# A change to a kernel

A Trainium2 kernel in raw Bass. Each change is traced through the code before it is run; then its result is given, and at the end why.

## The inputs

The reference program's inputs, by name, type and shape:

~~~text
x: float32 [128, 128, 256]
ctx_1024: float32 [128, 128, 256]
mask_1x1xSxS2_ik0: int32 [1, 1, 128, 128]
g_xattn: float32 [1]
g_ffn: float32 [1]
L0_xattn_Wv: float32 [256, 256]
L0_xattn_bv: float32 [256]
L0_xattn_Wk: float32 [256, 256]
L0_xattn_bk: float32 [256]
L0_xattn_Wq: float32 [256, 256]
L0_xattn_bq: float32 [256]
L0_xattn_Wo: float32 [256, 256]
L0_xattn_bo: float32 [256]
L0_ffn_weight: float32 [256, 256]
L0_ffn_aux_weight1: float32 [256, 256]
L0_ffn_aux_weight2: float32 [256, 256]
L0_ffn_bias: float32 [256]
~~~

## The kernel

This version passes the check below. Parts that the changes do not touch are left out, as marked.

~~~python
from contextlib import ExitStack
import concourse.bass as bass
from concourse import mybir
F32 = mybir.dt.float32
F32R = mybir.dt.float32r
I32 = mybir.dt.int32
ACT = mybir.ActivationFunctionType
ALU = mybir.AluOpType
AX = mybir.AxisListType
P = 128
E = 256
KT = E // P
H = 16
D = E // H
# ... lines 15 to 21 stand in the diff
X_RING = 7
Y_RING = 4
EPS = 1e-5
FAR = 2.0 ** 100
def gated_xattn_block(nc, x, ctx, mask, g_xattn, g_ffn, Wv, bv, Wk, bk, Wq, bq, Wo, bo,
                      W1, W2, W3, b_ffn, out):
    NP = x.shape[0] // PAIR
    NB = NP * PAIR
    LAST = NP + 4
    x_v = x.rearrange("(p b) s e -> s p b e", b=PAIR)
    ctx_v = ctx.rearrange("(p b) s e -> s p b e", b=PAIR)
    out_v = out.rearrange("(p b) s e -> s p b e", b=PAIR)
    with ExitStack() as stack:
        def sb(name, shape, dt=F32):
            return stack.enter_context(nc.sbuf_tensor(name, shape, dt))
        def psum(name, shape):
            return stack.enter_context(nc.psum_tensor(name, shape, F32))
        def sem(name):
# ... lines 40 to 46 stand in the diff
        bq_c, bk_c, bv_c = (sb(n, [P, KT]) for n in ("bq_c", "bk_c", "bv_c"))
        parity, one_row = sb("parity", [P, 2]), sb("one_row", [P, 2])
        q_scale = sb("q_scale", [P, 2])
        q_bias, k_bias = sb("q_bias", [P, KT, 2]), sb("k_bias", [P, KT, 2])
        bv_wide = sb("bv_wide", [P, KT, P])
        bo_raw, bf_raw, bo_g = sb("bo_raw", [1, E]), sb("bf_raw", [1, E]), sb("bo_g", [1, E])
        b_low = sb("b_low", [1, 2, E], F32R)
# ... lines 54 to 61 stand in the diff
        xn, yn = sb("xn", [P, PAIR, E]), sb("yn", [P, PAIR, E])
        xT, cT, yT, aT = (sb(n, [P, 2, KT, TOK], F32R) for n in ("xT", "cT", "yT", "aT"))
# ... lines 64 to 70 stand in the diff
        a_rows, den_wide, a_norm = (sb(n, [P, KT * TOK]) for n in ("a_rows", "den_wide", "a_norm"))
        den, den_r = sb("den", [P, 32]), sb("den_r", [P, 32])
# ... lines 73 to 86 stand in the diff
        ctx_landed = [sem(f"ctx_landed{i}") for i in range(2)]
        y_stored = [sem(f"y_stored{i}") for i in range(Y_RING)]
        sa_landed, a_landed, den_landed, r_landed, wide_landed = (sem(n) for n in (
            "sa_landed", "a_landed", "den_landed", "r_landed", "wide_landed"))
        (cT_done, cT_high, cT_ready, xT_done, xT_high, xT_ready, yT_done, yT_high, yT_ready, k_done, k_ready, q_done,
         q_ready, v_done, v_ready, o_done, y_ready, f_done, th_ready, res_ready, stat1_ready, stat2_ready, recip_ready,
         a_norm_ready, aT_high, aT_ready) = (sem(n) for n in (
             "cT_done", "cT_high", "cT_ready", "xT_done", "xT_high", "xT_ready", "yT_done", "yT_high", "yT_ready", "k_done",
# ... lines 95 to 111 stand in the diff
                eng.wait_ge(semaphore, value)
        def is_pair(p):
            return 0 <= p < NP
        def is_batch(i):
            return 0 <= i < NB
        def flat(a):
            return a.rearrange("p a b -> p (a b)")
        def heads_of(slot):
            return [(j, (slot // 2) * 2 * G + 2 * j + slot % 2) for j in range(G)]
        mask_landed, setup_split = sem("mask_landed"), sem("setup_split")
        @block.sync
        def _(sp):
            def load_weight(dst, src, landed):
                sp.dma_start(dst[:], src.rearrange("(k p) n -> p k n", p=P)).then_inc(landed, 16)
            def load_column(dst, src, landed):
                sp.dma_start(dst[:], src.rearrange("(k p) -> p k", p=P), allow_slow_non_contiguous=True).then_inc(landed, 16)
# ... lines 128 to 130 left out
            def load_ctx(p):
                wait(sp, cT_done, p - 1)
                sp.dma_start(ctx_in[p % 2][:], ctx_v[:, p]).then_inc(ctx_landed[p % 2], 16)
            def load_first():
# ... lines 135 to 142 left out
                for j, src in enumerate((g_xattn, g_ffn)):
                    sp.dma_start(gates[:, j:j + 1], src.rearrange("(a n) -> a n", a=1).to_broadcast([P, 1])).then_inc(mask_landed, 16)
# ... lines 145 to 148 left out
            def load_later():
                for dst, src in ((w2_s, W2), (w3_s, W3), (w1_s, W1)):
                    load_weight(dst, src, later_landed)
                for m in range(KT):
                    for a in range(2):
                        sp.dma_start(wo_raw[a * 64:(a + 1) * 64, m, :], wo_rows(Wo, m)[a]).then_inc(later_landed, 16)
                        sp.dma_start(bv_c[a * 64:(a + 1) * 64, m:m + 1],
                                     bv.rearrange("(m j a d) -> m a j d", m=KT, a=2, d=D)[m, a].unsqueeze(2),
                                     allow_slow_non_contiguous=True).then_inc(bias_landed, 16)
# ... lines 158 to 163 stand in the diff
                sp.dma_start(b_rows[1:2, :, :].bitcast(F32), b_low[:].bitcast(F32)).then_inc(later_landed, 16)
            def write_reciprocals(p):
                sp.wait_ge(recip_ready, p + 1)
                wait(sp, wide_landed, 16 * p)
                sp.dma_start(scratch_r, den_r[:]).then_inc(r_landed, 16)
            def read_wide(p):
                sp.wait_ge(r_landed, 16 * (p + 1))
                wait(sp, a_norm_ready, p)
                sp.dma_start(den_wide[:], scratch_r.unsqueeze(1).to_broadcast([2 * G, D, KT * TOK])).then_inc(wide_landed, 16)
            def write_a(p):
                sp.wait_ge(a_ready, 2 * p + 2)
                wait(sp, a_landed, 16 * p)
                wait(sp, den_landed, 16 * p)
                sp.dma_start(scratch_a.rearrange("a r c -> r a c"),
                             a_den[p % 2][:].rearrange("p a m n q -> p a (m n q)")).then_inc(sa_landed, 16)
            def read_den(p):
                sp.wait_ge(sa_landed, 16 * (p + 1))
                wait(sp, recip_ready, p)
                rows = scratch_a.rearrange("a (j r) c -> (a j) r c", j=G)
                sp.dma_start(den[:], rows[:, D, :]).then_inc(den_landed, 16)
            def read_a(p):
                wait(sp, a_norm_ready, p)
                rows = scratch_a.rearrange("a (j r) c -> (a j) r c", j=G)
                sp.dma_start(a_rows[:], rows[:, 0:D, :]).then_inc(a_landed, 16)
            def store(p):
                sp.wait_ge(res_ready, p + 1)
# ... lines 190 to 204 stand in the diff
                    read_wide(t - 2)
                if is_pair(t + 4):
                    load_x(t + 4)
            for i in range(Y_RING):
# ... lines 209 to 236 stand in the diff
                normalise(0, xn, x_in[p % X_RING], xn_ready)
            def normalise_y(p):
                wait(pool, yT_done, p)
# ... lines 240 to 248 stand in the diff
                pool.wait_ge(wide_landed, 16 * (p + 1))
                wait(pool, aT_high, p)
                nc.gpsimd.tensor_tensor(a_norm[:], a_rows[:], den_wide[:], ALU.mult).then_inc(a_norm_ready, 1)
            def low_of_a(p):
                pool.wait_ge(aT_high, p + 1)
                wait(pool, o_done, p)
                nc.gpsimd.tensor_tensor(flat(aT[:, 1]), a_norm[:], flat(aT[:, 0]), ALU.subtract).then_inc(aT_ready, 1)
# ... lines 256 to 260 left out
            nc.gpsimd.memset(b_rows[:].rearrange("p a b -> p (a b)").bitcast(F32), 0.0).then_inc(consts_ready, 1)
            for i in range(2):
                nc.gpsimd.memset(neg_max[i][:].rearrange("p a b -> p (a b)"), 0.0).then_inc(consts_ready, 1)
# ... lines 264 to 266 left out
            for i in range(2):
                nc.gpsimd.memset(v_ones[i][:].rearrange("p a b c -> p (a b c)"), 1.0).then_inc(consts_ready, 1)
            for t in range(LAST + 1):
                if is_pair(t + 2) or is_pair(t - 4):
                    if is_pair(t + 2):
                        pool.wait_ge(stat1_ready, t + 3)
# ... lines 273 to 292 stand in the diff
            TERMS = [(k, a, b) for k in range(KT) for a, b in PARTS]
            def transposes(dst, src):
                for k in range(KT):
                    for b in range(PAIR):
                        last = nc.tensor.transpose(dst[:, k * TOK + b * P:k * TOK + (b + 1) * P], src[:, b, k * P:(k + 1) * P], ident[:])
                return last
            def project_T(dst, w, src):
                for m in range(KT):
                    for n, (k, a, b) in enumerate(TERMS):
                        last = nc.tensor.matmul(dst[:, m * TOK:(m + 1) * TOK], w[:, a, k, m * P:(m + 1) * P], src[:, b, k, :],
                                                start=(n == 0), stop=(n == len(TERMS) - 1))
                return last
            def project(dst, src, w, bias=None):
                for i in range(PAIR):
                    o = dst[:, i * E:(i + 1) * E]
                    if bias is not None:
                        nc.tensor.matmul(o, ones_wide[:], bias, start=True, stop=False)
                    for n, (k, a, b) in enumerate(TERMS):
                        last = nc.tensor.matmul(o, src[:, a, k, i * P:(i + 1) * P], w[:, b, k, :],
# ... lines 312 to 363 stand in the diff
                    last = nc.tensor.transpose(ps_x[:, s, :], flat(neg_max[i % 2][:])[:, first:first + P], ident[:])
                last.then_inc(max_turned, 1)
            def scores_T(i):
# ... lines 367 to 382 stand in the diff
                        last = nc.tensor.matmul(ps_x[j * ROWS:(j + 1) * ROWS, s, :], v_ones[p % 2][:, n, h, :],
                                                probs[i % 2][:, j, s, :], start=True, stop=True, tile_position=(0, j * ROWS))
                last.then_inc(pv_done, 1)
            x_flat = ps_x[:].rearrange("p a b -> p (a b)")
            def turn_weight(w):
                for k in range(KT):
                    for j in range(KT):
                        last = nc.tensor.transpose(x_flat[:, j * E + k * P:j * E + (k + 1) * P], w[:, k, j * P:(j + 1) * P], ident[:])
                last.then_inc(setup_pe, 1)
            def multiply(w_T, rhs):
                for m in range(KT):
                    for k in range(KT):
                        last = nc.tensor.matmul(x_flat[:, m * E:(m + 1) * E], w_T[:, k, m * P:(m + 1) * P], rhs[:, k, :],
                                                start=(k == 0), stop=(k == KT - 1))
                last.then_inc(setup_pe, 1)
# ... lines 398 to 404 stand in the diff
                    turn_weight(w2_s)
                if stage == 2:
                    pe.wait_ge(setup_dve, W2_T)
                    multiply(wT_s, w3_s)
                if stage == 3:
                    pe.wait_ge(setup_dve, W23)
                    turn_weight(w1_s)
                if stage == 4:
                    pe.wait_ge(setup_dve, W1_T)
                    multiply(wT_s, w23_s)
                if stage == 5:
                    pe.wait_ge(setup_dve, W123)
                    pe.wait_ge(consts_ready, ONES)
                    o = x_flat[:, 0:E]
                    nc.tensor.matmul(o, ones_row[:], bo_raw[:], start=True, stop=False)
                    for k in range(KT):
                        last = nc.tensor.matmul(o, bv_wide[:, k, :], wo_raw[:, k, :], start=False, stop=(k == KT - 1))
                    last.then_inc(setup_pe, 1)
            pe.wait_ge(consts_ready, IDENT)
            turn_ctx(0)
            pe.wait_ge(setup_dve, SETUP_K)
            make_k(0)
            turn_x(0)
# ... lines 428 to 450 stand in the diff
                            setup(4)
                            setup(5)
                            pe.wait_ge(setup_dve, OUT_BIAS)
                    if is_batch(i - 1):
# ... lines 455 to 463 stand in the diff
                        if is_pair(t - 3):
                            make_o(t - 3)
# ... lines 466 to 478 stand in the diff
                act.wait_ge(done, count)
                wait(act, free, freed)
                nc.scalar.activation(flat(dst[:, 0]), src, ACT.Copy).then_inc(ready, 1)
            def high_of_ctx(p):
                wait(act, k_done, p)
                high(cT, ps_m[BANK["cT"]][:], cT_done, p + 1, v_done, p, cT_high)
# ... lines 485 to 490 left out
            def spread(dst, src, scale, bias, ready):
                for m in range(KT):
                    for a in range(2):
                        last = nc.scalar.activation(dst[:, :, 2 * m + a, :], src[:, m * TOK:(m + 1) * TOK].rearrange("p (n q) -> p n q", q=P),
                                                    ACT.Identity, bias=bias[:, m, a:a + 1], scale=scale[:, a:a + 1])
                last.then_inc(ready, 1)
            def spread_k(p):
                act.wait_ge(k_done, p + 1)
                wait(act, t_done, 2 * (p - 1))
                spread(k_aug[p % 2], ps_m[BANK["k"]], parity, k_bias, k_ready)
            def spread_q(p):
                act.wait_ge(q_done, p + 1)
                wait(act, t_done, 2 * (p - 1))
                spread(q_aug[p % 2], ps_m[BANK["q"]], q_scale, q_bias, q_ready)
            def keep_v(p):
                act.wait_ge(v_done, p + 1)
                wait(act, pv_done, 2 * (p - 1))
                nc.scalar.activation(v_ones[p % 2][:].rearrange("p n h c -> p (n h) c")[:, :, 0:D],
# ... lines 509 to 524 stand in the diff
                wait(act, sa_landed, 16 * (p - 1))
                nc.scalar.activation(a_den[p % 2][:, :, :, n, :].rearrange("p a m q -> p m a q"),
                                     ps_x[:].rearrange("p (m a) q -> p m a q", a=2), ACT.Copy).then_inc(a_ready, 1)
            def tanh(p):
                act.wait_ge(f_done, p + 1)
                wait(act, res_ready, p)
                nc.scalar.activation(flat(th[:]), ps_m[BANK["f"]][:], ACT.Tanh).then_inc(th_ready, 1)
            act.wait_ge(mask_landed, MASKED)
            nc.scalar.activation(tgates[:], gates[:], ACT.Tanh).then_inc(setup_act, 1)
            high_of_ctx(0)
            high_of_x(0)
            act.wait_ge(setup_dve, Q_SCALE)
            spread_k(0)
            spread_q(0)
# ... lines 539 to 544 stand in the diff
                        high_of_a(t - 3)
# ... lines 546 to 568 stand in the diff
                nc.vector.tensor_copy(flat(dst[:, 0]), flat(src[:])).then_inc(setup_split, 1)
            def rest(dst, src, count):
                dve.wait_ge(setup_split, count)
                return nc.vector.tensor_tensor(flat(dst[:, 1]), flat(src[:]), flat(dst[:, 0]), ALU.subtract)
            def setup_spreads():
                dve.wait_ge(consts_ready, IDENT)
# ... lines 575 to 577 left out
                nc.vector.tensor_reduce(one_row[:, 1:2], columns[:, 0, :], AX.X, ALU.add).then_inc(setup_dve, 1)
                dve.wait_ge(setup_dve, SPREADS)
                dve.wait_ge(first_landed, FIRST)
                nc.vector.tensor_scalar(q_scale[:], parity[:], float(D) ** -0.5, None, ALU.mult).then_inc(setup_split, 1)
                wide = [P, KT, 2]
                nc.vector.tensor_tensor(k_bias[:], bk_c[:].unsqueeze(2).to_broadcast(wide), parity[:].unsqueeze(1).to_broadcast(wide),
                                        ALU.mult).then_inc(setup_split, 1)
                dve.wait_ge(setup_split, 2)
                nc.vector.tensor_tensor(k_bias[:], k_bias[:], one_row[:].unsqueeze(1).to_broadcast(wide), ALU.add)
                nc.vector.tensor_tensor(q_bias[:], bq_c[:].unsqueeze(2).to_broadcast(wide), q_scale[:].unsqueeze(1).to_broadcast(wide),
                                        ALU.mult).then_inc(setup_dve, 1)
            def setup_weights():
                for n, (dst, src) in enumerate(((wk_s, wk_raw), (wq_s, wq_raw), (wv_s, wv_raw))):
                    split(dst, src)
# ... lines 592 to 597 stand in the diff
                if stage == 0:
                    nc.vector.tensor_copy(far_T[:], ps_x[:, 0, :]).then_inc(setup_dve, 1)
                if 1 <= stage <= 4:
                    dst = (wT_s, w23_s, wT_s, w123_s)[stage - 1]
                    if stage == 4:
                        dve.wait_ge(bias_landed, 16 * 2 * KT)
                        nc.vector.tensor_copy(bv_wide[:], bv_c[:].unsqueeze(2).to_broadcast([P, KT, P]))
                    nc.vector.tensor_copy(flat(dst[:]), flat(ps_x[:])).then_inc(setup_dve, 1)
                if stage == 5:
                    dve.wait_ge(setup_act, 1)
                    nc.vector.tensor_scalar(flat(wo_g[:]), flat(wo_raw[:]), tgates[:, 0:1], None, ALU.mult)
                    nc.vector.tensor_scalar(bo_g[:], ps_x[0:1].rearrange("p a b -> p (a b)")[:, 0:E], tgates[0:1, 0:1], None,
                                            ALU.mult).then_inc(setup_dve, 1)
            def setup_later():
                dve.wait_ge(setup_dve, OUT_BIAS)
                nc.vector.tensor_copy(b_rows[0:1, 0, :], bo_g[:])
                nc.vector.tensor_copy(b_rows[0:1, 1, :], bf_raw[:]).then_inc(setup_dve, 1)
                dve.wait_ge(setup_dve, HIGH_ROWS)
                nc.vector.tensor_tensor(b_low[:, 0, :], bo_g[:], b_rows[0:1, 0, :], ALU.subtract)
                nc.vector.tensor_tensor(b_low[:, 1, :], bf_raw[:], b_rows[0:1, 1, :], ALU.subtract).then_inc(setup_dve, 1)
                for n, (dst, src) in enumerate(((wo_s, wo_g), (wf_s, w123_s))):
                    split(dst, src)
                    last = rest(dst, src, 6 + n)
                last.then_inc(setup_dve, 1)
# ... lines 622 to 624 left out
            def low_of_ctx(p):
                low(cT, ps_m[BANK["cT"]][:], cT_high, p + 1, cT_ready)
            def low_of_x(p):
                low(xT, ps_m[BANK["xT"]][:], xT_high, p + 1, xT_ready)
            def low_of_y(p):
                low(yT, ps_m[BANK["yT"]][:], yT_high, p + 1, yT_ready)
            steps = [0]
            def moments(which, src, ready):
                for i in range(PAIR):
                    last = nc.vector.bn_stats(stat6[:, which, i, :], src[:, i, :])
                last.then_inc(dve_step, 1)
                steps[0] += 1
                dve.wait_ge(dve_step, steps[0])
                for i in range(PAIR):
                    last = nc.vector.bn_aggr(stat2[:, which, i, :], stat6[:, which, i, :])
# ... lines 640 to 670 stand in the diff
                wait(dve, r_landed, 16 * p)
                nc.vector.reciprocal(den_r[:], den[:]).then_inc(recip_ready, 1)
            def finish(p):
                dve.wait_ge(th_ready, p + 1)
                tile = flat(y[p % Y_RING][:])
                nc.vector.scalar_tensor_tensor(tile, flat(th[:]), tgates[:, 1:2], tile, ALU.mult, ALU.add).then_inc(res_ready, 1)
# ... lines 677 to 680 left out
            low_of_ctx(0)
            low_of_x(0)
            setup_mask()
            moments_of_x(1)
            dve.wait_ge(consts_ready, MAX_ZEROS)
# ... lines 686 to 729 stand in the diff
def kernel(**inputs):
    import numpy as np
    import concourse.bacc as bacc
# ... lines 733 to 744 left out
~~~

## The check

Each version is built for the chip and then run in the instruction-level simulator with its race detector on. The run must end, and the outputs must be finite and agree with the reference within bounds. A version can fail by a data race, a semaphore race, a deadlock, NaN or inf, wrong values, a read of memory that it has not written, or a refusal by the build. The simulator fills memory that was never written with NaN and refuses most reads of bytes that still belong to an earlier tile.

## Change 1, to the kernel above

~~~diff
--- before.py
+++ after.py
@@ -15,7 +15,7 @@
 G = 4
 ROWS = 2 * D
 SLOTS = H // G
-HALF = G // 2
+SB = G - 1
 PAIR = 2
 TOK = PAIR * P
 SPAN = P + D
@@ -40,7 +40,7 @@
             return stack.enter_context(nc.semaphore(name))
         ident = sb("ident", [P, P])
         mask_i = sb("mask_i", [P, P], I32)
-        far, far_T = sb("far", [P, P]), sb("far_T", [P, P])
+        far, far_T, ident_r = (sb(n, [P, P], F32R) for n in ("far", "far_T", "ident_r"))
         wq_raw, wk_raw, wv_raw, wo_raw = (sb(n, [P, KT, E]) for n in ("wq_raw", "wk_raw", "wv_raw", "wo_raw"))
         w1_s, w2_s, w3_s = (sb(n, [P, KT, E]) for n in ("w1_s", "w2_s", "w3_s"))
         wq_s, wk_s, wv_s, wo_s, wf_s = (sb(n, [P, 2, KT, E], F32R) for n in ("wq_s", "wk_s", "wv_s", "wo_s", "wf_s"))
@@ -54,8 +54,7 @@
         b_rows = sb("b_rows", [P, 2, E], F32R)
         ones_wide = sb("ones_wide", [P, P], F32R)
         ones_row = sb("ones_row", [1, P])
-        c_zero, c_eps, c_minus_half, c_three_halves = (sb(n, [P, 2 * PAIR]) for n in (
-            "c_zero", "c_eps", "c_minus_half", "c_three_halves"))
+        c_eps, c_minus_half = sb("c_eps", [P, 2 * PAIR]), sb("c_minus_half", [P, 2 * PAIR])
         gates, tgates = sb("gates", [P, 2]), sb("tgates", [P, 2])
         x_in = [sb(f"x_in{i}", [P, PAIR, E]) for i in range(X_RING)]
         ctx_in = [sb(f"ctx_in{i}", [P, PAIR, E]) for i in range(2)]
@@ -64,7 +63,7 @@
         q_aug = [sb(f"q_aug{i}", [P, PAIR, SLOTS, P]) for i in range(2)]
         k_aug = [sb(f"k_aug{i}", [P, PAIR, SLOTS, P]) for i in range(2)]
         v_ones = [sb(f"v_ones{i}", [P, PAIR, H, 2 * D]) for i in range(2)]
-        energy = [sb(f"energy{i}", [P, G, SLOTS, P]) for i in range(2)]
+        energy = [sb(f"energy{i}", [P, SB, SLOTS, P]) for i in range(2)]
         neg_max = [sb(f"neg_max{i}", [P, SLOTS, SPAN]) for i in range(2)]
         probs = [sb(f"probs{i}", [P, G, SLOTS, P]) for i in range(2)]
         a_den = [sb(f"a_den{i}", [P, 2, KT, PAIR, P]) for i in range(2)]
@@ -73,14 +72,14 @@
         y = [sb(f"y{i}", [P, PAIR, E]) for i in range(Y_RING)]
         th = sb("th", [P, PAIR, E])
         stat6, stat2 = sb("stat6", [P, 2, PAIR, 6]), sb("stat2", [P, 2, PAIR, 2])
-        ln_t = sb("ln_t", [P, 5, 2 * PAIR])
+        ln_t = sb("ln_t", [P, 4, 2 * PAIR])
         wT_s, w23_s, w123_s, wo_g = y[1], y[2], y[3], yn
         scratch_a = nc.dram_tensor("scratch_a", [2, P, KT * TOK], F32, kind="Internal").ap()
         scratch_r = nc.dram_tensor("scratch_r", [2 * G, KT * TOK], F32, kind="Internal").ap()
         ps_s = psum("ps_s", [P, G, SLOTS, P])
         ps_x = psum("ps_x", [P, SLOTS, P])
         ps_m = [psum(f"ps_m{i}", [P, 512]) for i in range(3)]
-        BANK = {"v": 0, "yT": 0, "o": 0, "cT": 1, "k": 1, "f": 1, "xT": 2, "q": 2}
+        BANK = {"k": 0, "v": 0, "cT": 1, "xT": 1, "q": 1, "f": 2, "yT": 2, "o": 2}
         first_landed, later_landed, bias_landed = sem("first_landed"), sem("later_landed"), sem("bias_landed")
         consts_ready, setup_pe, setup_act, setup_dve = sem("consts_ready"), sem("setup_pe"), sem("setup_act"), sem("setup_dve")
         x_landed = [sem(f"x_landed{i}") for i in range(X_RING)]
@@ -95,17 +94,18 @@
              "k_ready", "q_done", "q_ready", "v_done", "v_ready", "o_done", "y_ready", "f_done", "th_ready", "res_ready",
              "stat1_ready", "stat2_ready", "recip_ready", "a_norm_ready", "aT_high", "aT_ready"))
         xn_ready, yn_ready = sem("xn_ready"), sem("yn_ready")
-        s_done, max_turned, q_ready2, t_done, pv_done, a_ready = (sem(n) for n in (
-            "s_done", "max_turned", "q_ready2", "t_done", "pv_done", "a_ready"))
-        energy_ready, max_ready, t_masked, probs_ready = (sem(n) for n in (
-            "energy_ready", "max_ready", "t_masked", "probs_ready"))
+        (s_done, max_direct, max_ready, max_turned, q_ready2, t_done, t_masked, exp_direct, probs_ready, pv_done,
+         a_ready) = (sem(n) for n in (
+             "s_done", "max_direct", "max_ready", "max_turned", "q_ready2", "t_done", "t_masked", "exp_direct",
+             "probs_ready", "pv_done", "a_ready"))
+        energy_ready = sem("energy_ready")
         masked = sem("masked")
         ln_step, dve_step = sem("ln_step"), sem("dve_step")
         IDENT, ONES, MAX_ZEROS, V_ONES = 2, 3, 5, 7
         (SPREADS, Q_SCALE, SETUP_K, SETUP_Q, SETUP_V, FAR_READY, FAR_T, W2_T, W23, W1_T, W123, OUT_BIAS,
          HIGH_ROWS, LOW_ROWS, SETUP_O) = range(1, 16)
         FIRST, MASKED, LATER = 16 * 5, 16 * 3, 16 * 9
-        RSTD = 9
+        RSTD = 6
         block = stack.enter_context(nc.Block())
         def wait(eng, semaphore, value):
             if value > 0:
@@ -158,6 +158,7 @@
                 for dst, src in ((bo_raw, bo), (bf_raw, b_ffn)):
                     sp.dma_start(dst[:], src.rearrange("(a n) -> a n", a=1)).then_inc(later_landed, 16)
                 load_x(2)
+                load_ctx(2)
                 load_x(3)
             def low_rows():
                 sp.wait_ge(setup_dve, LOW_ROWS)
@@ -190,15 +191,16 @@
                 sp.dma_start(out_v[:, p], y[p % Y_RING][:]).then_inc(y_stored[p % Y_RING], 16)
             load_first()
             load_later()
-            for t in range(LAST + 1):
-                if is_pair(t + 2):
-                    load_ctx(t + 2)
-                if is_pair(t - 5):
-                    store(t - 5)
+            for t in range(LAST + 2):
+                if is_pair(t - 6):
+                    store(t - 6)
                 if t == 1:
                     low_rows()
                 if is_pair(t - 2):
                     write_a(t - 2)
+                if is_pair(t + 3):
+                    load_ctx(t + 3)
+                if is_pair(t - 2):
                     read_den(t - 2)
                     read_a(t - 2)
                     write_reciprocals(t - 2)
@@ -209,28 +211,32 @@
                 sp.wait_ge(y_stored[i], 16 * (NP // Y_RING))
         @block.gpsimd
         def _(pool):
-            for tile, value in ((c_zero, 0.0), (c_eps, EPS), (c_minus_half, -0.5), (c_three_halves, 1.5)):
+            for tile, value in ((c_eps, EPS), (c_minus_half, -0.5)):
                 nc.gpsimd.memset(tile[:], value)
             nc.gpsimd.memset(ident[:], 0.0).then_inc(consts_ready, 1)
             pool.wait_ge(consts_ready, 1)
             nc.gpsimd.affine_select(out=ident[:], in_=ident[:], compare_op=ALU.not_equal, fill=1.0, base=0,
                                     pattern=[[-1, P]], channel_multiplier=1).then_inc(consts_ready, 1)
             def rstd(run):
-                vp, r, a, b, nm = (ln_t[:, j, :] for j in range(5))
-                moments = stat2[:].rearrange("p a b z -> p (a b) z")
-                mean, var = moments[:, :, 0], moments[:, :, 1]
-                steps = ((vp, var, c_eps[:], ALU.add), (r, vp, c_minus_half[:], ALU.pow),
-                         (a, r, r, ALU.mult), (b, a, vp, ALU.mult), (a, b, c_minus_half[:], ALU.mult),
-                         (b, a, c_three_halves[:], ALU.add), (r, r, b, ALU.mult),
-                         (a, mean, r, ALU.mult), (nm, c_zero[:], a, ALU.subtract))
-                for i, step in enumerate(steps):
-                    nc.gpsimd.tensor_tensor(*step).then_inc(ln_step, 1)
-                    pool.wait_ge(ln_step, RSTD * run + i + 1)
+                vp, r, a, b = (ln_t[:, j, :] for j in range(4))
+                var = stat2[:].rearrange("p a b z -> p (a b) z")[:, :, 1]
+                nc.gpsimd.tensor_tensor(vp, var, c_eps[:], ALU.add).then_inc(ln_step, 1)
+                pool.wait_ge(ln_step, RSTD * run + 1)
+                nc.gpsimd.tensor_tensor(r, vp, c_minus_half[:], ALU.pow).then_inc(ln_step, 1)
+                pool.wait_ge(ln_step, RSTD * run + 2)
+                nc.gpsimd.tensor_tensor(a, r, r, ALU.mult).then_inc(ln_step, 1)
+                pool.wait_ge(ln_step, RSTD * run + 3)
+                nc.gpsimd.tensor_tensor(b, a, vp, ALU.mult).then_inc(ln_step, 1)
+                pool.wait_ge(ln_step, RSTD * run + 4)
+                nc.gpsimd.tensor_scalar(a, b, -0.5, 1.5, ALU.mult, ALU.add).then_inc(ln_step, 1)
+                pool.wait_ge(ln_step, RSTD * run + 5)
+                nc.gpsimd.tensor_tensor(r, r, a, ALU.mult).then_inc(ln_step, 1)
+                pool.wait_ge(ln_step, RSTD * run + 6)
             def normalise(which, dst, src, ready):
                 for i in range(PAIR):
                     j = which * PAIR + i
-                    nc.gpsimd.tensor_scalar(dst[:, i, :], src[:, i, :], ln_t[:, 1, j:j + 1], ln_t[:, 4, j:j + 1],
-                                            ALU.mult, ALU.add).then_inc(ready, 1)
+                    nc.gpsimd.tensor_scalar(dst[:, i, :], src[:, i, :], stat2[:, which, i, 0:1], ln_t[:, 1, j:j + 1],
+                                            ALU.subtract, ALU.mult).then_inc(ready, 1)
             def normalise_x(p):
                 wait(pool, xT_done, p)
                 pool.wait_ge(x_landed[p % X_RING], 16 * (p // X_RING + 1))
@@ -240,9 +246,10 @@
                 pool.wait_ge(y_ready, p + 1)
                 normalise(1, yn, y[p % Y_RING], yn_ready)
             def mask_energy(i):
-                for j in range(G):
-                    pool.wait_ge(energy_ready, 2 * i + j // HALF + 1)
-                    nc.gpsimd.tensor_tensor(energy[i % 2][:, j], energy[i % 2][:, j], far[:].unsqueeze(1).to_broadcast([P, SLOTS, P]),
+                for j in range(SB):
+                    pool.wait_ge(energy_ready, 2 * i + j // 2 + 1)
+                    nc.gpsimd.tensor_tensor(energy[i % 2][:, j], energy[i % 2][:, j],
+                                            far[:].bitcast(F32).unsqueeze(1).to_broadcast([P, SLOTS, P]),
                                             ALU.add).then_inc(masked, 1)
             def divide_a(p):
                 pool.wait_ge(a_landed, 16 * (p + 1))
@@ -273,20 +280,19 @@
                     if is_pair(t - 4):
                         pool.wait_ge(stat2_ready, t - 3)
                     rstd(t + 2)
-                if is_pair(t - 4):
-                    normalise_y(t - 4)
                 if is_batch(2 * t):
                     if t == 0:
                         pool.wait_ge(setup_dve, FAR_READY)
                     mask_energy(2 * t)
+                if is_pair(t - 4):
+                    normalise_y(t - 4)
                 if is_pair(t - 3):
                     divide_a(t - 3)
-                if is_pair(t + 2):
-                    normalise_x(t + 2)
-                if is_pair(t - 3):
                     low_of_a(t - 3)
                 if is_batch(2 * t + 1):
                     mask_energy(2 * t + 1)
+                if is_pair(t + 2):
+                    normalise_x(t + 2)
         @block.tensor
         def _(pe):
             PARTS = ((0, 0), (0, 1), (1, 0))
@@ -312,52 +318,54 @@
                                                 start=(n == 0 and bias is None), stop=(n == len(TERMS) - 1))
                 return last
             def turn_ctx(p):
-                wait(pe, th_ready, p - 5)
+                wait(pe, q_ready, p)
                 pe.wait_ge(ctx_landed[p % 2], 16 * (p // 2 + 1))
                 transposes(ps_m[BANK["cT"]], ctx_in[p % 2]).then_inc(cT_done, 1)
             def turn_x(p):
-                wait(pe, q_ready, p)
+                pe.wait_ge(cT_ready, p + 1)
                 pe.wait_ge(xn_ready, PAIR * (p + 1))
                 transposes(ps_m[BANK["xT"]], xn).then_inc(xT_done, 1)
             def turn_y(p):
-                wait(pe, v_ready, min(p + 5, NP))
+                wait(pe, th_ready, p)
                 pe.wait_ge(yn_ready, PAIR * (p + 1))
                 transposes(ps_m[BANK["yT"]], yn).then_inc(yT_done, 1)
             def make_k(p):
+                wait(pe, v_ready, p)
                 pe.wait_ge(cT_ready, p + 1)
                 project_T(ps_m[BANK["k"]], wk_s, cT).then_inc(k_done, 1)
             def make_q(p):
                 pe.wait_ge(xT_ready, p + 1)
                 project_T(ps_m[BANK["q"]], wq_s, xT).then_inc(q_done, 1)
             def make_v(p):
-                wait(pe, y_ready, p - 3)
-                pe.wait_ge(cT_ready, p + 1)
+                pe.wait_ge(k_ready, p + 1)
                 project(ps_m[BANK["v"]], cT, wv_s).then_inc(v_done, 1)
             def make_o(p):
                 if p == 0:
                     pe.wait_ge(setup_dve, SETUP_O)
                     pe.wait_ge(later_landed, LATER + 16)
                 wait(pe, yT_ready, p)
-                wait(pe, v_ready, min(p + 4, NP))
                 pe.wait_ge(aT_ready, p + 1)
                 project(ps_m[BANK["o"]], aT, wo_s, b_rows[:, 0, :]).then_inc(o_done, 1)
             def make_f(p):
-                wait(pe, k_ready, min(p + 6, NP))
+                wait(pe, y_ready, min(p + 2, NP))
                 pe.wait_ge(yT_ready, p + 1)
                 project(ps_m[BANK["f"]], yT, wf_s, b_rows[:, 1, :]).then_inc(f_done, 1)
             def scores(i):
                 p, n = i // 2, i % 2
                 pe.wait_ge(k_ready, p + 1)
                 pe.wait_ge(q_ready, p + 1)
-                wait(pe, t_masked, 2 * (i - 1))
+                wait(pe, t_masked, i - 1)
+                wait(pe, exp_direct, i - 1)
                 for s in range(SLOTS):
                     for j in range(G):
                         rows = slice(j * ROWS, (j + 1) * ROWS)
-                        last = nc.tensor.matmul(ps_s[:, j, s, :], q_aug[p % 2][rows, n, s, :], k_aug[p % 2][rows, n, s, :],
-                                                start=True, stop=True, tile_position=(j * ROWS, 0))
-                last.then_inc(s_done, 1)
+                        nc.tensor.matmul(ps_s[:, j, s, :], q_aug[p % 2][rows, n, s, :], k_aug[p % 2][rows, n, s, :],
+                                         start=(j < SB or s == 0), stop=(j < SB), tile_position=(j * ROWS, 0), skip_group_check=True)
+                nc.tensor.matmul(ps_s[:, SB], ident_r[:], far[:].unsqueeze(1).to_broadcast([P, SLOTS, P]), start=False, stop=True,
+                                 skip_group_check=True).then_inc(s_done, 1)
             def turn_max(i):
-                pe.wait_ge(max_ready, 2 * (i + 1))
+                pe.wait_ge(max_ready, i + 1)
+                pe.wait_ge(max_direct, i + 1)
                 wait(pe, a_ready, i - 1)
                 for s in range(SLOTS):
                     first = s * SPAN + s % 2 * D
@@ -367,16 +375,19 @@
                 p, n = i // 2, i % 2
                 pe.wait_ge(q_ready2, i + 1)
                 wait(pe, energy_ready, 2 * min(i + 2, NB))
+                wait(pe, max_direct, min(i + 2, NB))
                 for s in range(SLOTS):
                     for j in range(G):
                         rows = slice(j * ROWS, (j + 1) * ROWS)
-                        last = nc.tensor.matmul(ps_s[:, j, s, :], k_aug[p % 2][rows, n, s, :], q_aug[p % 2][rows, n, s, :],
-                                                start=True, stop=True, tile_position=(j * ROWS, 0))
-                last.then_inc(t_done, 1)
+                        nc.tensor.matmul(ps_s[:, j, s, :], k_aug[p % 2][rows, n, s, :], q_aug[p % 2][rows, n, s, :],
+                                         start=(j > 0 or s == 0), stop=(j > 0), tile_position=(j * ROWS, 0), skip_group_check=True)
+                nc.tensor.matmul(ps_s[:, 0], ident_r[:], far_T[:].unsqueeze(1).to_broadcast([P, SLOTS, P]), start=False, stop=True,
+                                 skip_group_check=True).then_inc(t_done, 1)
             def weigh_values(i):
                 p, n = i // 2, i % 2
                 pe.wait_ge(v_ready, p + 1)
-                pe.wait_ge(probs_ready, 2 * (i + 1))
+                pe.wait_ge(probs_ready, i + 1)
+                pe.wait_ge(exp_direct, i + 1)
                 wait(pe, q_ready2, min(i + 2, NB))
                 for s in range(SLOTS):
                     for j, h in heads_of(s):
@@ -398,7 +409,7 @@
             def setup(stage):
                 if stage == 0:
                     pe.wait_ge(setup_dve, FAR_READY)
-                    nc.tensor.transpose(ps_x[:, 0, :], far[:], ident[:]).then_inc(setup_pe, 1)
+                    nc.tensor.transpose(ps_x[:, 0, :], far[:].bitcast(F32), ident[:]).then_inc(setup_pe, 1)
                 if stage == 1:
                     pe.wait_ge(setup_dve, FAR_T)
                     pe.wait_ge(later_landed, LATER)
@@ -428,23 +439,27 @@
             pe.wait_ge(setup_dve, SETUP_Q)
             make_q(0)
             pe.wait_ge(setup_dve, SETUP_V)
+            make_v(0)
+            turn_ctx(1)
             for t in range(LAST + 1):
                 for half in range(2):
                     i = 2 * t + half
                     if is_batch(i - 3):
                         weigh_values(i - 3)
+                    if i == 0:
+                        pe.wait_ge(setup_dve, FAR_READY)
                     if is_batch(i):
                         scores(i)
                     if half == 0:
-                        if is_pair(t):
-                            make_v(t)
                         if t == 0:
                             setup(0)
                         if is_pair(t + 1):
-                            turn_ctx(t + 1)
+                            turn_x(t + 1)
                         if t == 0:
                             setup(1)
                     else:
+                        if is_pair(t - 4):
+                            turn_y(t - 4)
                         if is_pair(t + 1):
                             make_q(t + 1)
                         if t == 0:
@@ -455,9 +470,7 @@
                         turn_max(i - 1)
                     if half == 0:
                         if is_pair(t + 1):
-                            turn_x(t + 1)
-                        if is_pair(t - 4):
-                            turn_y(t - 4)
+                            make_k(t + 1)
                         if t == 0:
                             setup(2)
                     else:
@@ -466,13 +479,15 @@
                     if is_batch(i - 1):
                         scores_T(i - 1)
                     if half == 0:
-                        if is_pair(t + 1):
-                            make_k(t + 1)
+                        if is_pair(t - 5):
+                            make_f(t - 5)
                         if t == 0:
                             setup(3)
                     else:
-                        if is_pair(t - 4):
-                            make_f(t - 4)
+                        if is_pair(t + 1):
+                            make_v(t + 1)
+                        if is_pair(t + 2):
+                            turn_ctx(t + 2)
         @block.scalar
         def _(act):
             def high(dst, src, done, count, free, freed, ready):
@@ -509,16 +524,18 @@
                                      ps_m[BANK["v"]][:].rearrange("p (g d) -> p g d", d=D), ACT.Copy).then_inc(v_ready, 1)
             def keep_energy(i):
                 act.wait_ge(s_done, i + 1)
-                wait(act, max_ready, 2 * (i - 1))
-                for c in range(2):
-                    banks = slice(c * HALF, (c + 1) * HALF)
+                wait(act, max_ready, i - 1)
+                for banks in (slice(0, 2), slice(2, SB)):
                     nc.scalar.activation(energy[i % 2][:, banks].rearrange("p j s k -> p (j s k)"),
                                          ps_s[:, banks].rearrange("p j s k -> p (j s k)"), ACT.Copy).then_inc(energy_ready, 1)
+            def exponents_direct(i):
+                act.wait_ge(t_done, i + 1)
+                wait(act, pv_done, i - 1)
+                nc.scalar.activation(flat(probs[i % 2][:, 0]), flat(ps_s[:, 0]), ACT.Exp).then_inc(exp_direct, 1)
             def exponents(i):
-                for c in range(2):
-                    act.wait_ge(t_masked, 2 * i + c + 1)
-                    tile = probs[i % 2][:, c * HALF:(c + 1) * HALF].rearrange("p j s q -> p (j s q)")
-                    nc.scalar.activation(tile, tile, ACT.Exp).then_inc(probs_ready, 1)
+                act.wait_ge(t_masked, i + 1)
+                tile = probs[i % 2][:, 1:].rearrange("p j s q -> p (j s q)")
+                nc.scalar.activation(tile, tile, ACT.Exp).then_inc(probs_ready, 1)
             def keep_a(i):
                 p, n = i // 2, i % 2
                 act.wait_ge(pv_done, i + 1)
@@ -539,6 +556,15 @@
             for t in range(LAST + 1):
                 for half in range(2):
                     i = 2 * t + half
+                    if half == 0:
+                        if is_pair(t + 1):
+                            high_of_ctx(t + 1)
+                        if is_pair(t):
+                            if t < 2:
+                                act.wait_ge(consts_ready, V_ONES)
+                            keep_v(t)
+                    elif is_pair(t - 5):
+                        tanh(t - 5)
                     if is_batch(i - 3):
                         keep_a(i - 3)
                     if half == 1 and is_pair(t - 3):
@@ -546,23 +572,23 @@
                     if is_batch(i):
                         keep_energy(i)
                     if half == 0:
-                        if is_pair(t):
-                            if t < 2:
-                                act.wait_ge(consts_ready, V_ONES)
-                            keep_v(t)
-                        if is_pair(t + 1):
-                            high_of_ctx(t + 1)
+                        if is_pair(t + 1):
                             high_of_x(t + 1)
+                        if is_batch(i - 2):
+                            exponents(i - 2)
+                        if is_pair(t + 1):
+                            spread_k(t + 1)
+                        if is_batch(i - 1):
+                            exponents_direct(i - 1)
+                    else:
                         if is_pair(t - 4):
                             high_of_y(t - 4)
-                    elif is_pair(t + 1):
-                        spread_q(t + 1)
-                    if is_batch(i - 1):
-                        exponents(i - 1)
-                    if half == 0 and is_pair(t + 1):
-                        spread_k(t + 1)
-                    if half == 1 and is_pair(t - 4):
-                        tanh(t - 4)
+                        if is_pair(t + 1):
+                            spread_q(t + 1)
+                        if is_batch(i - 1):
+                            exponents_direct(i - 1)
+                        if is_batch(i - 2):
+                            exponents(i - 2)
         @block.vector
         def _(dve):
             def split(dst, src):
@@ -592,6 +618,7 @@
                     rest(dst, src, 3 + n).then_inc(setup_dve, 1)
             def setup_mask():
                 dve.wait_ge(mask_landed, MASKED)
+                nc.vector.tensor_copy(ident_r[:], ident[:])
                 nc.vector.tensor_scalar(far[:], mask_i[:], 0, -FAR, ALU.is_equal, ALU.mult).then_inc(setup_dve, 1)
             def setup_product(stage):
                 dve.wait_ge(setup_pe, stage + 1)
@@ -640,31 +667,35 @@
                 last.then_inc(ready, 1)
             def moments_of_x(p):
                 dve.wait_ge(x_landed[p % X_RING], 16 * (p // X_RING + 1))
-                wait(dve, ln_step, RSTD * p)
+                wait(dve, xn_ready, PAIR * p)
                 moments(0, x_in[p % X_RING], stat1_ready)
-            def maxima(i, c):
-                dve.wait_ge(masked, 4 * i + HALF * (c + 1))
+            def maxima_of(i, banks, src):
+                out_v = neg_max[i % 2][:, :, D:].rearrange("p s (j c) -> p j s c", j=G)[:, banks, :, 0]
+                return nc.vector.tensor_reduce(out_v, src, AX.X, ALU.max, negate=True)
+            def maxima_direct(i):
+                dve.wait_ge(s_done, i + 1)
                 wait(dve, max_turned, i - 1)
-                banks = slice(c * HALF, (c + 1) * HALF)
-                out_v = neg_max[i % 2][:, :, D:].rearrange("p s (j c) -> p j s c", j=G)[:, banks, :, 0]
-                nc.vector.tensor_reduce(out_v, energy[i % 2][:, banks], AX.X, ALU.max, negate=True).then_inc(max_ready, 1)
+                maxima_of(i, slice(SB, G), ps_s[:, SB:]).then_inc(max_direct, 1)
+            def maxima(i):
+                dve.wait_ge(masked, SB * (i + 1))
+                maxima_of(i, slice(0, SB), energy[i % 2][:]).then_inc(max_ready, 1)
             def append_max(i):
                 dve.wait_ge(max_turned, i + 1)
                 q = q_aug[i // 2 % 2][:, i % 2]
                 nc.vector.tensor_tensor(flat(q), flat(q), flat(ps_x[:]), ALU.add).then_inc(q_ready2, 1)
-            def mask_transposed(i, c):
+            def mask_transposed(i):
                 dve.wait_ge(t_done, i + 1)
                 wait(dve, pv_done, i - 1)
-                banks = slice(c * HALF, (c + 1) * HALF)
-                nc.vector.tensor_tensor(probs[i % 2][:, banks].rearrange("p j s q -> p (j s) q"),
-                                        ps_s[:, banks].rearrange("p j s q -> p (j s) q"),
-                                        far_T[:].unsqueeze(1).to_broadcast([P, HALF * SLOTS, P]), ALU.add).then_inc(t_masked, 1)
+                nc.vector.tensor_tensor(probs[i % 2][:, 1:].rearrange("p j s q -> p (j s) q"),
+                                        ps_s[:, 1:].rearrange("p j s q -> p (j s) q"),
+                                        far_T[:].bitcast(F32).unsqueeze(1).to_broadcast([P, SB * SLOTS, P]), ALU.add).then_inc(t_masked, 1)
             def add_residual(p):
                 dve.wait_ge(o_done, p + 1)
                 wait(dve, y_stored[p % Y_RING], 16 * (p // Y_RING))
                 nc.vector.tensor_tensor(flat(y[p % Y_RING][:]), ps_m[BANK["o"]][:], flat(x_in[p % X_RING][:]), ALU.add).then_inc(y_ready, 1)
                 dve.wait_ge(y_ready, p + 1)
                 dve.wait_ge(ln_step, RSTD * (p + 6))
+                wait(dve, yn_ready, PAIR * p)
                 moments(1, y[p % Y_RING], stat2_ready)
             def reciprocals(p):
                 dve.wait_ge(den_landed, 16 * (p + 1))
@@ -686,44 +717,44 @@
             for t in range(LAST + 1):
                 for half in range(2):
                     i = 2 * t + half
+                    if half == 0 and is_pair(t + 1):
+                        low_of_ctx(t + 1)
                     if is_batch(i - 1):
-                        maxima(i - 1, 1)
-                    if half == 0 and is_pair(t - 5):
-                        finish(t - 5)
-                    if t == 0 and half == 0:
+                        maxima(i - 1)
+                    if is_batch(i):
+                        maxima_direct(i)
+                    if half == 0 and t == 0:
                         setup_product(0)
                         moments_of_x(2)
-                    if t == 0 and half == 1:
+                    if half == 1 and t == 0:
                         setup_product(4)
                         setup_product(5)
                     if is_batch(i - 1):
                         append_max(i - 1)
                     if half == 0:
                         if is_pair(t + 1):
-                            low_of_ctx(t + 1)
+                            low_of_x(t + 1)
                         if t == 0:
                             setup_product(1)
-                        if is_pair(t + 1):
-                            low_of_x(t + 1)
+                            setup_product(2)
+                            setup_product(3)
+                    else:
                         if is_pair(t - 4):
                             low_of_y(t - 4)
-                        if t == 0:
-                            setup_product(2)
-                            setup_product(3)
+                        if is_pair(t - 2):
+                            reciprocals(t - 2)
                     if is_batch(i - 1):
-                        mask_transposed(i - 1, 0)
-                        mask_transposed(i - 1, 1)
-                    if half == 1:
+                        mask_transposed(i - 1)
+                    if half == 0:
+                        if is_pair(t + 3):
+                            moments_of_x(t + 3)
+                    else:
                         if is_pair(t - 3):
                             add_residual(t - 3)
-                        if is_pair(t + 3):
-                            moments_of_x(t + 3)
-                    if t == 0 and half == 1:
-                        setup_later()
-                    if is_batch(i):
-                        maxima(i, 0)
-                    if half == 0 and is_pair(t - 2):
-                        reciprocals(t - 2)
+                        if is_pair(t - 5):
+                            finish(t - 5)
+                        if t == 0:
+                            setup_later()
 _INS = ["x", "ctx_1024", "mask_1x1xSxS2_ik0", "g_xattn", "g_ffn", "L0_xattn_Wv", "L0_xattn_bv", "L0_xattn_Wk",
         "L0_xattn_bk", "L0_xattn_Wq", "L0_xattn_bq", "L0_xattn_Wo", "L0_xattn_bo", "L0_ffn_weight",
         "L0_ffn_aux_weight1", "L0_ffn_aux_weight2", "L0_ffn_bias"]
~~~

### Trace

1. Hunks in order.
 - `HALF` becomes `SB = G - 1 = 3`.
 - `far`, `far_T` and the new `ident_r` are F32R.
 - `c_zero` and `c_three_halves` go; `energy` shrinks to 3 banks and `ln_t` to 4 rows.
 - `BANK` is redealt: bank 0 k/v, bank 1 cT/xT/q, bank 2 f/yT/o.
 - Semaphores `max_direct` and `exp_direct` are added, and `RSTD = 6`.
 - SP: `load_ctx` runs one pair earlier and `store` one trip later.
 - Pool: new `rstd`, `normalise` with the mean from `stat2`, reordered loop.
 - PE: new bank waits, mask matmuls into `ps_s[:, 3]` and `ps_s[:, 0]`, new order.
 - ACT: `exponents_direct`, reordered loop.
 - DVE: `maxima_direct`, changed waits in `moments`, reordered loop.

2. Space and counts. The new tile costs 512 bytes; each `energy` tile loses 2 KiB. SBUF shrinks. `rstd` increments `ln_step` six times, equal to `RSTD`. `c_eps` and `c_minus_half` carry no increment, so IDENT stays 2.

3. Mask matmul arithmetic. In `scores`, bank 3 gets `start=(j < SB or s == 0)`: only s=0 starts. By the Trainium skill's PSUM page that clears the bits of the whole bank on the quadrants written, so s=1..3 overwrite their clear columns. The closing `start=False` matmul of `ident_r` with broadcast `far` adds `far[q, key]` over 512 columns, exactly one bank. `scores_T` does the same in bank 0 with `far_T`. Values are 1, 0 and -2^100, exact in any rounding. The other banks start per slot and nothing accumulates in them.

4. Who writes the operands? `ident_r` is copied after `setup_spreads` waited for IDENT, and the next DVE instruction raises FAR_READY. PE waits `FAR_READY` before `scores(0)`. `setup(1)` waits `FAR_T` before any `scores_T`. Both operands are F32R, and the transpose and the Pool add take F32 bitcasts.

5. Does `scores(1)` overwrite `ps_s` before batch 0 is read? Its new waits have value 0. PE passes `setup(2)` first, which waits W2_T. DVE raises W2_T in `setup_product(1)`, after `maxima_direct(0)` and after `low_of_x(1)`. The latter waits `xT_high` 2, and ACT's `high_of_x(1)` follows `keep_energy(0)`. Both readers are therefore finished. For i=2, `t_masked` 1 and `exp_direct` 1 cover both readers of `scores_T(0)`.

6. `scores_T(i)` over `scores(i+1)`: `energy_ready` 2(i+2) covers banks 0-2, as ACT makes two increments over slices (0,2) and (2,3). `max_direct` i+2 covers bank 3. Pool's `j // 2 + 1` gives 1, 1, 2, matching. DVE reads bank 3 while ACT reads 0-2; later ACT reads bank 0 and DVE 1-3. No bank has two engines in it.

7. Bank 0. `make_k(p)` waits `v_ready` p; `make_v(p)` waits `k_ready` p+1. Bank 1: `turn_x(p)` waits `cT_ready` p+1, `make_q` waits `xT_ready`, `turn_ctx(p)` waits `q_ready` p. The PE order q(t+1), ctx(t+2), x(t+2) matches those waits.

8. Bank 2. The order is turn_y(p), make_o(p+1), make_f(p), turn_y(p+1). The waits are `yT_ready` p+1, `y_ready` min(p+2, NP), `th_ready` p+1: each names the previous tenant's reader. At the last trip t=NP+4, `make_f(NP-1)` waits `y_ready` NP, given by `add_residual(NP-1)` at t=NP+2.

9. cT in SBUF. `high_of_ctx(p)` waits `k_done` p and `v_done` p. `make_v(t)` now lies at the end of trip t-1 and `high_of_ctx(t+1)` opens ACT's trip t. `low_of_ctx` follows through `cT_high`. Closed.

10. `stat2` is now read by `normalise`. `moments_of_x(p)` waits `xn_ready` 2p, which lies behind both `rstd(p-1)` and the reads of the mean. `moments` of y waits `ln_step` 6(p+6), thus runs 0..p+5, and `yn_ready` 2p. The next mean cannot overtake a read. The formula (x - mean) * r equals the old one. The dependent Pool steps each wait on `ln_step`.

11. `neg_max`: `maxima` lost its `max_turned` wait, but `maxima_direct(i)` precedes it on DVE and waits `max_turned` i-1. `turn_max(i)` waits both maxima. `probs`: `mask_transposed` and `exponents_direct` wait `pv_done` i-1, and `weigh_values` waits `probs_ready` and `exp_direct`, each i+1.

12. Start-up deadlock? `make_v(0)` needs `spread_k(0)` and `turn_ctx(1)` needs `spread_q(0)`, both before ACT's loop. `high_of_ctx(1)` needs `cT_done` 2 and `v_done` 1, both before PE's loop. `keep_v(0)` needs V_ONES from Pool's prologue. Pool lines 264-266 are left out; if `rstd(1)` and `normalise_x(1)` stand there, they need `moments_of_x(1)` and `xT_done` 1, both reachable without ACT's loop.

13. DVE `moments_of_x(3)` at t=0 needs `normalise_x(2)`, now behind `mask_energy(1)`. That needs `keep_energy(1)`, hence `scores(1)`. PE reaches it after `setup(3)`, which needs W23, given before the DVE wait. No cycle.

14. Middle trip t=6. `moments_of_x(9)` needs `normalise_x(8)`, then `mask_energy(13)`, `keep_energy(13)`, `scores(13)`. The last needs `t_masked` 12 and `exp_direct` 12: `mask_transposed(11)` stands before the moments on DVE, and `exponents_direct(11)` is in ACT's half 0. Pool's `low_of_a(3)` needs `high_of_a(3)`, which needs `keep_a(10)`, then `weigh_values(10)`, which asks `probs_ready` 11 from `exponents(10)` in half 0 and `q_ready2` 12 from `append_max(11)`. `spread_k(7)` asks `t_done` 12 from `scores_T(11)`, which needs only `keep_energy(12)` and `maxima_direct(12)`, both earlier. `tanh(1)` needs `make_f(1)` in half 0 and `finish(0)` from trip 5. It closes.

15. SP. `load_ctx(2)` waits `cT_done` 1. `load_ctx(9)` at t=6 waits `cT_done` 8, from `turn_ctx(7)` at t=5. `add_residual(p)` at t=p+3 needs `store(p-4)`, at SP trip p+2, which needs `finish(p-4)` at DVE trip p+1. The range `LAST + 2` reaches `store(NP-1)` at t=NP+5. Closed.

16. Weighing. The riskiest access is `scores(1)` over unread `ps_s` banks, ordered only through the setup chain: `pe.wait_ge(setup_dve, W2_T)` closes it. The mask matmul after row-tiled ones shares its bank with row tile j=3 (or 0), but its full-array rows include that tile. The Trainium skill says matmuls complete in program order, but does not say outright that this mixed pair is safe from a collision. The remaining risk is there, in builder rules, and in the unseen prologue. The forecast is a pass.

Verdict before the run: it passes the check (chance of passing: 82 in 100).

### Result

The version passed the check. It also gave the right result on a Trainium2 chip.

## Why change 1 passed

A near version failed with a data race:

~~~text
PsumBankConflict: PSUM bank conflict (core 0): Activation READ(ps_m1) and the earlier PE WRITE(ps_m1) both use PSUM bank 6, partitions 0-31, and nothing orders them: the earlier instruction is PE instruction #48 and engine Activation is only synchronized with PE instructions through #32.
Prior Instruction I-4177 :  PE Matmult out=[dt.float32@ps_m1_set+384:[[512, 128], [1, 128]]] in=[dt.float32@ident_set:[[128, 128], [1, 128]], dt.float32@ctx_in1_set+384:[[512, 128], [1, 128]]] start_tensor_calc=True stop_tensor_calc=True is_transpose=True tile_size=(128, 128) tile_position=(0, 0)  update:S[cT_done]++1
[cut]
~~~

From that version to this one:

~~~diff
--- before.py
+++ after.py
@@ -319,5 +319,5 @@
                 return last
             def turn_ctx(p):
-                wait(pe, q_ready, p - 1)
+                wait(pe, q_ready, p)
                 pe.wait_ge(ctx_landed[p % 2], 16 * (p // 2 + 1))
                 transposes(ps_m[BANK["cT"]], ctx_in[p % 2]).then_inc(cT_done, 1)
~~~

The change puts ctx transposes and q in one bank: `"cT": 1, "xT": 1, "q": 1`. It also issues `turn_ctx(1)` before the loop, right behind `make_q(0)` and `make_v(0)`. Transposes must not overwrite q of pair 0 before ACT's `spread_q(0)` reads it. `wait(pe, q_ready, p)` keeps this: for p = 1 it asks for `q_ready` 1, which `spread_q(0)` raises.

With `p - 1` that wait asks for 0 and vanishes. `make_v(0)` waits only for `k_ready`, so q's reader stays unordered. The message gives PE instruction #48, a transpose of `ctx_in1` into `ps_m1`, and ACT synchronized through #32. Counted in matmuls and transposes, `turn_ctx(0)` 4, `make_k(0)` 12, `turn_x(0)` 4 and `make_q(0)` 12 end at #32; `make_v(0)` 12 and `turn_ctx(1)` 4 end at #48. The reader is unnamed, but this count points to `spread_q(0)`.

The rule is in the message (same bank and partitions, nothing ordering them) and in the Trainium skill's PSUM page, which keeps engines apart by bank and quadrant. In the earlier kernel cT shared bank 1 with k and f, and `turn_x` carried `wait(pe, q_ready, p)` for bank 2. The near version on a chip: not run.

The trace in hindsight. The forecast was right. Step 7 decided it: `turn_ctx(p)` waits `q_ready` p, the line the near version weakens.

Step 14 is false in "which needs only `keep_energy(12)` and `maxima_direct(12)`": `scores_T(11)` also waits `q_ready2` 12, from `append_max(11)`. That stands before the moments on DVE, so the conclusion holds.

Step 4 leans on the call of `setup_spreads`, which is left out; step 12 leans on Pool's left-out prologue and says so.

Step 16's doubt about a full-array matmul behind row tiles in one bank: the chip run gave the right result, which shows no harm there but states no general rule. The pass also settles its doubt about builder rules.

To carry over. When a change redeals PSUM banks and moves a producer ahead of the loop, list each bank's tenants in PE order. Check with real numbers that each writer waits for the previous tenant's last reader, first trip included.
